# A change to a kernel

A Trainium2 kernel in raw Bass. Each change is traced through the code before it is run; then its result is given, and at the end why.

## The inputs

From the reference program:

~~~python
kernel_name = 'mk_decoder_postln_d2_seqx_r8_03e50f'
~~~

The reference program's inputs, by name, type and shape:

~~~text
x: float32 [128, 64, 128]
ctx_1024: float32 [128, 64, 128]
mask_Bx1xS2_if1: int32 [128, 1, 64]
L0_attn_Wq: float32 [128, 128]
L0_attn_Wk: float32 [128, 128]
L0_attn_Wv: float32 [256, 128]
L0_attn_Wg: float32 [256, 128]
L0_attn_Wgk1: float32 [32, 128]
L0_attn_Wgk2: float32 [128, 32]
L0_attn_bgk2: float32 [128]
L0_attn_Wout: float32 [128, 256]
L0_attn_rms_w: float32 [64]
L0_xattn_Wq: float32 [128, 128]
L0_xattn_bq: float32 [128]
L0_xattn_Wk: float32 [128, 128]
L0_xattn_bk: float32 [128]
L0_xattn_Wo: float32 [128, 128]
L0_xattn_bo: float32 [128]
L0_ffn_w_gate: float32 [512, 128]
L0_ffn_w_up: float32 [512, 128]
L0_ffn_w_down: float32 [128, 512]
L1_attn_W_attn: float32 [128, 384]
L1_attn_b_attn: float32 [384]
L1_attn_W_proj: float32 [128, 128]
L1_attn_b_proj: float32 [128]
L1_attn_temperature: float32 [1]
L1_xattn_Wq: float32 [128, 128]
L1_xattn_Wk: float32 [128, 128]
L1_xattn_Wv: float32 [128, 128]
L1_xattn_Wo: float32 [128, 128]
L1_ffn_base_w: float32 [128, 128]
L1_ffn_base_b: float32 [128]
L1_ffn_lora_A: float32 [128, 8]
L1_ffn_lora_B: float32 [8, 8, 128]
L1_ffn_router_w: float32 [8, 128]
L1_ffn_router_b: float32 [8]
~~~

## The kernel

This version passes the check below. Parts that the changes do not touch are left out, as marked.

~~~python
from contextlib import ExitStack
import numpy as np
import concourse.bass as bass
from concourse import mybir
SUBLAYERS = 6
NSEQ, SEQ, D = 128, 64, 128
P = 128
TILE = 2 * SEQ
NT = NSEQ * SEQ // TILE
G = 4
NG = NT // G
GW = G * TILE
H, HD = 16, 8
OH = H // 2
QH = H // 4
GH, GDK, GDV = 4, 32, 64
LEVELS = 6
HALF = SEQ // 2
# ... lines 19 to 21 left out
E, R = 8, 8
LN_EPS = 1e-5
# ... lines 24 to 33 left out
X = mybir.AxisListType.X
# ... lines 35 to 57 left out
    rows = np.zeros((P, 2, 32), np.float32)
# ... lines 59 to 84 left out
def back(g, p, t, k):
    groups, t = (t - k) // G, (t - k) % G
    g, p = g + groups, (p + groups) % 2
    if isinstance(g, int) and not 0 <= g < NG:
        return None
    return g, p, t
def drive(eng, early, halves, lag, peel=2):
    if not isinstance(halves, tuple):
        halves = (halves,)
    for part in range(G * len(halves)):
        early(0, 0, part)
    def group(g, p, last=False):
# ... lines 97 to 116 left out
    def new(self, *names):
        for n in names:
            self.sems[n] = self.nc.alloc_semaphore(name=f"{self.tag}_{n}")
# ... lines 120 to 126 left out
    def await_nth(self, eng, name, g, n, per):
        eng.wait_ge(self.sems[name], g * per + n)
# ... lines 129 to 131 left out
    def free_group(self, eng, name, g, per, turn=2):
        if not (isinstance(g, int) and g < turn):
            eng.wait_ge(self.sems[name], (g - turn) * per + per)
    def free_last(self, eng, name, g, t, k):
        if isinstance(g, int) and g * G + t < k:
            return
        eng.wait_ge(self.sems[name], g * G + (t + 1 - k))
# ... lines 139 to 144 left out
def tokens(sh, g, t=0, n=G):
    return sh.xs[:, bass.ds(g * GW + t * TILE, n * TILE)]
def vector_norm_tile(nc, eng, sh, b, c, g, p, t, out_ps):
    c.await_tile(eng, "out_done", g, t)
    if t == 0:
        c.free_group(eng, "norm", g, 1, turn=2)
    nc.vector.tensor_tensor(b.h[:, p, t, :], out_ps[:, t * D:(t + 1) * D], tokens(sh, g, t, 1), ALU.add) \
        .then_inc(c["h"], 1)
    vector_stats(nc, eng, b, c, g, p, t)
# ... lines 154 to 159 left out
    c.await_tile(eng, "stats", g, G - 1)
    nc.vector.tensor_tensor(b.dm[:, :], st[:, :, 1], st[:, :, 4], ALU.subtract).then_inc(c["moments"], 1)
    nc.vector.tensor_tensor(b.sm[:, :], st[:, :, 1], st[:, :, 4], ALU.add).then_inc(c["moments"], 1)
    nc.vector.tensor_tensor(b.sv[:, :], st[:, :, 2], st[:, :, 5], ALU.add).then_inc(c["moments"], 1)
    c.await_nth(eng, "moments", g, 3, 7)
    nc.vector.tensor_tensor(b.dm2[:, :], b.dm[:, :], b.dm[:, :], ALU.mult).then_inc(c["moments"], 1)
    nc.vector.tensor_scalar(b.mean[:, p, :], b.sm[:, :], 0.5, None, ALU.mult).then_inc(c["moments"], 1)
# ... lines 167 to 172 left out
def scalar_norm_group(nc, eng, sh, b, c, g, p):
    c.await_nth(eng, "moments", g, 7, 7)
    nc.scalar.activation(b.lnv[:, p, :], b.ve[:, p, :], ACT.Ln).then_inc(c["lnv"], 1)
    c.await_nth(eng, "lnv", g, 1, 1)
    c.free_group(eng, "newton", g, 4)
    nc.scalar.activation(b.rs0[:, p, :], b.lnv[:, p, :], ACT.Exp, scale=-0.5).then_inc(c["rs0"], 1)
# ... lines 179 to 190 left out
        last = nc.vector.tensor_scalar(tokens(sh, g, t, 1), b.h[:, p, t, :], b.mean[:, p, t:t + 1],
                                       b.rstd[:, p, t:t + 1], ALU.subtract, ALU.mult)
    last.then_inc(c["norm"], 1)
def pool_fetch(nc, eng, sh, b, c, g, p, bias=None):
    c.free_group(eng, "xT_done", g, 1)
    nc.gpsimd.tensor_copy(b.xg[:, p, :], tokens(sh, g)).then_inc(c["xg"], 1)
    if bias is not None:
        x = tokens(sh, g).rearrange("q (t d) -> q t d", d=D)
        nc.gpsimd.tensor_tensor(x, x, bias.unsqueeze(1).to_broadcast([P, G, D]), ALU.add) \
            .then_inc(c["xr"], 1)
def tensor_xT(nc, eng, sh, b, c, g, p, bank):
    c.await_nth(eng, "xg", g, 1, 1)
    for t in range(G):
        last = nc.tensor.transpose(bank[:, t * TILE:(t + 1) * TILE],
                                   b.xg[:, p, t * D:(t + 1) * D], sh.ident[:, :])
    last.then_inc(c["xT_done"], 1)
def scalar_xT(nc, eng, b, c, g, p, bank):
    c.await_nth(eng, "xT_done", g, 1, 1)
    nc.scalar.activation(b.xT[:, p, :], bank[:, :], ACT.Copy).then_inc(c["xT"], 1)
def common_buffers(sb, b):
    b.xg = sb("xg", [P, 2, GW], F32)
    b.xT = sb("xT", [P, 2, GW], F32)
    b.h = sb("h", [P, 2, G, D], F32)
    b.stats = sb("stats", [P, 2, G, 6], F32)
    b.mean = sb("mean", [P, 2, G], F32)
    b.ve = sb("ve", [P, 2, G], F32)
    b.dm, b.sm, b.sv, b.dm2, b.vn = (sb(n, [P, G], F32) for n in ("dm", "sm", "sv", "dm2", "vn"))
    b.rstd = sb("rstd", [P, 2, G], F32)
# ... lines 219 to 223 left out
COMMON_SEMS = ("xg", "xr", "xT_done", "xT", "out_done", "h", "stats", "moments", "lnv", "rs0", "newton", "norm")
def norm_buffers(sb, b):
    b.h = sb("h", [P, 2, G, D], F32)
    b.stats = sb("stats", [P, 2, G, 6], F32)
    b.dm, b.sm, b.sv, b.dm2, b.v1, b.v2, b.vv, b.shift = (
        sb(n, [P, G], F32) for n in ("dm", "sm", "sv", "dm2", "v1", "v2", "vv", "shift"))
    b.rstd = sb("rstd", [P, 2, G], F32)
    b.nshift = sb("nshift", [P, 2, G], F32)
# ... lines 232 to 234 left out
    c.await_tile(eng, "out_done", g, t)
    c.free_tile(eng, "norm", g, t)
# ... lines 237 to 244 left out
    c.await_tile(eng, "stats", g, G - 1)
    nc.gpsimd.tensor_tensor(b.dm[:, :], st[:, :, 1], st[:, :, 4], ALU.subtract).then_inc(c["rstd"], 1)
    nc.gpsimd.tensor_tensor(b.sm[:, :], st[:, :, 1], st[:, :, 4], ALU.add).then_inc(c["rstd"], 1)
    nc.gpsimd.tensor_tensor(b.sv[:, :], st[:, :, 2], st[:, :, 5], ALU.add).then_inc(c["rstd"], 1)
    c.await_nth(eng, "rstd", g, 3, NORM_OPS)
    nc.gpsimd.tensor_tensor(b.dm2[:, :], b.dm[:, :], b.dm[:, :], ALU.mult).then_inc(c["rstd"], 1)
    nc.gpsimd.tensor_scalar(b.v1[:, :], b.sv[:, :], 1.0 / D, LN_EPS, ALU.mult, ALU.add).then_inc(c["rstd"], 1)
    c.await_nth(eng, "rstd", g, 4, NORM_OPS)
    hold(eng, c)
    nc.gpsimd.tensor_scalar(b.v2[:, :], b.dm2[:, :], half / 2.0 / D, 1.0, ALU.mult, ALU.mult).then_inc(c["rstd"], 1)
    c.await_nth(eng, "rstd", g, 6, NORM_OPS)
    nc.gpsimd.tensor_tensor(b.vv[:, :], b.v1[:, :], b.v2[:, :], ALU.add).then_inc(c["rstd"], 1)
    c.await_nth(eng, "rstd", g, 7, NORM_OPS)
    c.free_group(eng, "norm", g, G)
    nc.gpsimd.tensor_tensor(b.rstd[:, p, :], b.vv[:, :], sh.neg_half[:, :], ALU.pow).then_inc(c["rstd"], 1)
    c.await_nth(eng, "rstd", g, 8, NORM_OPS)
    nc.gpsimd.tensor_tensor(b.shift[:, :], b.sm[:, :], b.rstd[:, p, :], ALU.mult).then_inc(c["rstd"], 1)
    c.await_nth(eng, "rstd", g, 9, NORM_OPS)
    hold(eng, c)
    nc.gpsimd.tensor_scalar(b.nshift[:, p, :], b.shift[:, :], -0.5, 1.0, ALU.mult, ALU.mult).then_inc(c["rstd"], 1)
# ... lines 265 to 270 left out
def tensor_scores(nc, S, still, spread, start=True, stop=True):
# ... lines 272 to 284 left out
    pp = t % 2
    c.await_tile(eng, "scores", g, t)
    m = mx[:, pp, :].rearrange("q (r j) -> q r j", j=QH)
    nc.vector.tensor_reduce(m, quads(S), X, ALU.max).then_inc(c["mx"], 1)
    c.await_tile(eng, "mx", g, t)
# ... lines 290 to 292 left out
def attention_over_keys(nc, sh, kind, a):
    causal = kind == "causal"
    masked = kind == "masked"
    with ExitStack() as ctx:
        b = Shared()
        def sb(name, shape, dt=F32):
            return ctx.enter_context(nc.sbuf_tensor(f"{kind}_{name}", shape, dt))
        def bank(name, n=1):
            return ctx.enter_context(nc.psum_tensor(f"{kind}_{name}", [P, n * 512], F32))
        norm_buffers(sb, b)
        b.xg = sb("xg", [P, 2, GW])
        b.xT = sb("xT", [P, 2, GW])
# ... lines 305 to 311 left out
        mx = sb("mx", [P, 2, H])
# ... lines 313 to 320 left out
            ones = sb("ones", [P, P])
# ... lines 322 to 331 left out
        S = bank("S", 4)
        T, E_ = bank("T"), bank("E")
        OB = [bank("O0"), bank("O1")]
# ... lines 335 to 339 left out
        loads = [(wq[:, :], a["wq"]), (wk[:, :], a["wk"]), (wo[:, :], a["wo"]), (wv[:, :], a["wv"]),
                 (heads[:, :], sh.dram["quad_heads"]), (sum_rows[:, :, :], sh.dram["sum_rows"])]
# ... lines 342 to 349 left out
        NW = 16 * len(loads)
# ... lines 351 to 391 left out
            def slot(g, p, t):
                if (n := back(g, p, t, 3)) and n[2] == G - 1:
                    pool_moments(nc, pool, sh, b, c, n[0], n[1])
# ... lines 395 to 413 left out
            def turn_x(g, p):
                if causal:
                    c.free_group(pe, "v", g, 2, turn=1)
                else:
                    c.await_nth(pe, "kT", g, 1, 1)
                c.await_nth(pe, "xg", g, 1, 1)
                for t in range(G):
                    last = nc.tensor.transpose(E_[:, t * TILE:(t + 1) * TILE], b.xg[:, p, t * D:(t + 1) * D],
                                               sh.ident[:, :])
                last.then_inc(c["xT_done"], 1)
# ... lines 424 to 570 left out
                nc.vector.tensor_scalar(bv_all[:, :], ones[:, :], bv[:, 0:1], None, ALU.mult).then_inc(c["prep"], 1)
                nc.vector.reciprocal(qscale[:, :], temp[:, :]).then_inc(c["prep"], 1)
                nc.vector.tensor_copy(bias_left[:, :], bias_left_f[:, :]).then_inc(c["prep"], 1)
                nc.vector.tensor_copy(bias_right[:, :], bias_right_f[:, :]).then_inc(c["prep"], 1)
                dve.wait_ge(c["prep"], 4)
                nc.vector.tensor_scalar(bq[:, :], bq[:, :], qscale[:, 0:1], None, ALU.mult).then_inc(c["prep"], 1)
# ... lines 577 to 581 left out
                nc.vector.tensor_copy(mask_f[:, :], mask_i[:, :]).then_inc(c["prep"], 1)
# ... lines 583 to 594 left out
            def slot(g, p, t):
                if n := back(g, p, t, 3):
                    weighted(*n)
                if n := back(g, p, t, 0):
                    vector_softmax_in(nc, dve, c, S, mx, pe_in, n[0], n[2])
                if n := back(g, p, t, 3):
                    gg, p2, tt = n
                    if tt == 0:
                        c.await_nth(dve, "xr" if causal else "xg", gg, 1, 1)
                    vector_residual(nc, dve, sh, b, c, gg, p2, tt, OB[tt % 2][:, 2 * P:2 * P + D])
            drive(dve, lambda g, p, part: None, (lambda g, p, t: None, slot), 3, peel=4)
def attention_over_queries(nc, sh, a):
    with ExitStack() as ctx:
        b = Shared()
        def sb(name, shape, dt=F32):
            return ctx.enter_context(nc.sbuf_tensor(f"cross_{name}", shape, dt))
        def bank(name, n=1):
            return ctx.enter_context(nc.psum_tensor(f"cross_{name}", [P, n * 512], F32))
        norm_buffers(sb, b)
        b.xg = sb("xg", [P, 2, GW])
        b.xT = sb("xT", [P, 2, GW])
# ... lines 616 to 624 left out
        mx = sb("mx", [P, 2, H])
# ... lines 626 to 628 left out
        sums, rinv = sb("sums", [P, 2, H]), sb("rinv", [P, 2, H])
        oT = sb("oT", [P, 2, 2, SEQ])
        S = bank("S", 4)
        E_ = bank("E")
        OB = bank("O", 2)
        OUT = bank("OUT")
# ... lines 635 to 639 left out
        loads = [(wq[:, :], a["wq"]), (wk[:, :], a["wk"]), (wo[:, :], a["wo"]),
                 (heads[:, :], sh.dram["quad_heads"]),
                 (bq[:, :], a["bq"].rearrange("(n a) -> n a", a=1)), (bk[:, :], a["bk"].rearrange("(n a) -> n a", a=1)),
                 (bo[:, :], a["bo"].rearrange("(a n) -> a n", a=1).to_broadcast([P, D]))]
        NW = 16 * len(loads)
# ... lines 645 to 797 left out
            nc.vector.tensor_scalar(bq[:, :], bq[:, :], qscale[:, 0:1], None, ALU.mult).then_inc(c["prep"], 1)
# ... lines 799 to 804 left out
                c.await_tile(dve, "sums", g, t)
# ... lines 806 to 814 left out
            def slot(g, p, t):
                if n := back(g, p, t, 0):
                    vector_softmax_in(nc, dve, c, S, mx, pe_in, n[0], n[2])
                if n := back(g, p, t, 3):
                    gg, p2, tt = n
                    if tt == 0:
                        c.await_nth(dve, "xr", gg, 1, 1)
                    vector_residual(nc, dve, sh, b, c, gg, p2, tt, OUT[:, tt * D:(tt + 1) * D])
                if n := back(g, p, t, 1):
                    scale_values(*n)
# ... lines 825 to 830 left out
def gated_linear_attention(nc, sh, a):
    with ExitStack() as ctx:
        b = Shared()
        def sb(name, shape, dt=F32):
            return ctx.enter_context(nc.sbuf_tensor(f"gla_{name}", shape, dt))
        def bank(name, n=1):
            return ctx.enter_context(nc.psum_tensor(f"gla_{name}", [P, n * 512], F32))
        VW = GH * GDV
        b.xg, b.xT = sb("xg", [P, 2, GW]), sb("xT", [P, 2, GW])
# ... lines 840 to 872 left out
        OB, OUT = bank("OB"), bank("OUT")
# ... lines 874 to 880 left out
        UP, FINE, LOW, AT, R = LEVELS - 2, 2, LEVELS - 1, LEVELS, 5
# ... lines 882 to 991 left out
        def _(pe):
# ... lines 993 to 998 left out
            def turn_x(g, p):
                c.await_nth(pe, "xg", g, 1, 1)
                if g >= 1:
                    c.await_nth(pe, "ex", g - 1, G, G)
                for t in range(G):
                    last = nc.tensor.transpose(EA[:, t * TILE:(t + 1) * TILE],
                                               b.xg[:, p, t * D:(t + 1) * D], sh.ident[:, :])
                last.then_inc(c["xT_done"], 1)
# ... lines 1007 to 1023 left out
            def decay_sums(g, p, t):
                for s_ in range(2):
                    rows = slice(s_ * SEQ, (s_ + 1) * SEQ)
# ... lines 1027 to 1029 left out
            def gram(g, p, i):
                free_back(pe, "at", g, i, AT, 1)
                for level in range(LEVELS):
# ... lines 1033 to 1038 left out
                    for t in range(2):
                        for s_ in range(2):
                            for h in range(GH):
                                rows = slice(h * GDK, (h + 1) * GDK)
# ... lines 1043 to 1053 left out
            def mix(g, p, i):
                await_pair(pe, "at", g, i, AT, AT)
                free_back(pe, "o", g, i, 1, 1)
                for t in range(2):
                    for h in range(GH):
                        for s_ in range(2):
                            rows = slice(s_ * SEQ, (s_ + 1) * SEQ)
# ... lines 1061 to 1064 left out
            def turn(g, i, bank_):
# ... lines 1066 to 1136 left out
        def _(act):
# ... lines 1138 to 1141 left out
            def inputs(g, p):
                c.await_nth(act, "xT_done", g, 1, 1)
                c.free_group(act, "vg_done", g, G)
                nc.scalar.activation(b.xT[:, p, :], EA[:, :], ACT.Copy).then_inc(c["xT"], 1)
# ... lines 1146 to 1167 left out
            def gates(g, p):
                c.await_nth(act, "vg", g, G, G)
                c.free_group(act, "yg", g, 2)
                nc.scalar.activation(gate[:, p, :, :], vg[:, p, :, VW:], ACT.Silu).then_inc(c["gate"], 1)
                nc.scalar.preload_act_table_set("natural_log_exp_and_others")
# ... lines 1173 to 1181 left out
            def cross(g, i):
                await_pair(act, "gram", g, i, 1, 1)
                free_back(act, "o_done", g, i, 1, 2)
                for s_ in range(2):
                    rows = slice(s_ * SEQ, s_ * SEQ + HALF)
# ... lines 1187 to 1189 left out
            def outputs(g, p, i):
                await_pair(act, "o_done", g, i, 1, 1)
                if i == 0:
                    c.free_group(act, "y", g, 2)
                nc.scalar.activation(o[:, p, 2 * i:2 * i + 2, :], OB[:, :].rearrange("q (t n) -> q t n", n=VW), ACT.Copy) \
                    .then_inc(c["o"], 1)
# ... lines 1196 to 1200 left out
            def turned(g, i, bank_):
                await_pair(act, "yT_done", g, i, 1, 1)
                free_pair(act, "out_done", g, i, 1, 1)
                nc.scalar.activation(yT[:, i, :, :], bank_[:, :].rearrange("q (t n) -> q t n", n=VW), ACT.Copy) \
                    .then_inc(c["yT"], 1)
            def normalise(g, p, t):
                c.await_nth(act, "rstd", g, 4, 4)
                nc.scalar.activation(tokens(sh, g, t, 1), b.h[:, p, t, :], ACT.Identity,
                                     bias=b.nshift[:, p, t:t + 1], scale=b.rstd[:, p, t:t + 1]).then_inc(c["norm"], 1)
# ... lines 1210 to 1255 left out
        def _(dve):
# ... lines 1257 to 1292 left out
            def place(g, p, i):
# ... lines 1294 to 1306 left out
                base = (LEVELS - 2) * HALF
# ... lines 1308 to 1324 left out
            def refine_roots(g):
# ... lines 1326 to 1331 left out
                c.await_nth(dve, "r", g, 4, R)
                c.free_group(dve, "y", g, 2, turn=1)
                nc.vector.tensor_tensor(rs[:, :], r3[:, :], r0[:, :], ALU.mult).then_inc(c["r"], 1)
            def scaled(g, p, i):
                c.await_nth(dve, "r", g, R, R)
# ... lines 1337 to 1342 left out
            def residual(g, p, i):
                if i == 0:
                    c.free_group(dve, "norm", g, G)
                await_pair(dve, "out_done", g, i, 1, 1)
# ... lines 1347 to 1350 left out
                for t in (2 * i, 2 * i + 1):
                    nc.vector.bn_stats(b.stats[:, p, t, :], b.h[:, p, t, :]).then_inc(c["stats"], 1)
            def moments(g, p):
                c.await_nth(dve, "stats", g, G, G)
                c.free_group(dve, "rstd", g, 4)
                for t in range(G):
                    nc.vector.bn_aggr(b.mv[:, p, t, :], b.stats[:, p, t, :]).then_inc(c["moments"], 1)
# ... lines 1358 to 1384 left out
def quantised_ffn(nc, sh, a):
    with ExitStack() as ctx:
        b = Shared()
        def sb(name, shape, dt=F32):
            return ctx.enter_context(nc.sbuf_tensor(f"ffn_{name}", shape, dt))
        def bank(name, dt=F32):
            return ctx.enter_context(nc.psum_tensor(f"ffn_{name}", [P, 512 if dt == F32 else 1024], dt))
# ... lines 1392 to 1395 left out
        neg_half = sb("neg_half", [P, G])
# ... lines 1397 to 1402 left out
        ones = sb("ones", [P, P])
        ident = sb("ident", [P, P], F16)
# ... lines 1405 to 1407 left out
        xp, xr = sb("xp", [P, 2, GW]), sb("xr", [P, 2, GW])
# ... lines 1409 to 1414 left out
        XT, HT = bank("XT", F16), bank("HT", F16)
        OUT = [bank("OUT0"), bank("OUT1")]
# ... lines 1417 to 1422 left out
        loads = [(w[0][:, :], a["w_gate_T"]), (w[1][:, :], a["w_up_T"]),
                 (w[2][:, :].rearrange("q (n d) -> q n d", n=NCH), a["w_down_T"].rearrange("(n q) d -> q n d", q=P))]
        NW = 16 * len(loads)
# ... lines 1426 to 1428 left out
        def _(sp):
            for dst, src in loads:
                sp.dma_start(dst, src).then_inc(c["weights"], 16)
            sp.wait_ge(c["weights"], NW)
        @block.gpsimd
        def _(pool):
            nc.gpsimd.memset(ones[:, :], 1.0).then_inc(c["ones"], 1)
            nc.gpsimd.memset(back_off[:, :], -HALF_OFFSET).then_inc(c["ones"], 1)
            nc.gpsimd.memset(neg_half[:, :], -0.5).then_inc(c["ones"], 1)
            pool.wait_ge(c["ones"], 3)
            pool.wait_ge(c["prep"], 1)
            def early(g, p, part):
                if part == 0:
# ... lines 1442 to 1455 left out
                    nc.gpsimd.tensor_scalar(xr[:, p, :], xp[:, p, :], 1.0, ROUND_HALF, ALU.mult, ALU.add) \
                        .then_inc(c["xr"], 1)
# ... lines 1458 to 1466 left out
            def quantise_inner(g, p, t):
# ... lines 1468 to 1470 left out
                nc.gpsimd.tensor_scalar(hr[:, t % 2, :], hh[:, t % 2, :], hs[:, p, t:t + 1], ROUND_HALF,
                                        ALU.mult, ALU.add).then_inc(c["hr"], 1)
# ... lines 1473 to 1477 left out
            def norm_scales(g, p):
                c.await_nth(pool, "moments", g, G, G)
# ... lines 1480 to 1484 left out
                nc.gpsimd.tensor_tensor(b.rstd[:, p, :], b.ve[:, p, :], neg_half[:, :], ALU.pow).then_inc(c["rstd"], 1)
# ... lines 1486 to 1492 left out
            def slot(g, p, t):
                if n := back(g, p, t, 1):
                    quantise_inner(*n)
                if (n := back(g, p, t, 3)) and n[2] == G - 1:
                    norm_scales(n[0], n[1])
            drive(pool, early, slot, 3, peel=4)
        @block.tensor
        def _(pe):
            pe.wait_ge(c["ones"], 3)
            pe.wait_ge(c["wabs"], 3)
            nc.tensor.matmul(WS[:, 0:3], ones[:, :], wabs[:, :], start=True, stop=True).then_inc(c["wsum"], 1)
            pe.wait_ge(c["prep"], 1)
            def early(g, p, part):
                if part == 2:
                    c.await_nth(pe, "xr", g, 1, 1)
                    c.free_group(pe, "xqT", g, 1, turn=1)
                    for t in range(G):
                        last = nc.tensor.transpose(XT[:, t * P:(t + 1) * P],
                                                   low_half(xr[:, p, t * D:(t + 1) * D]), ident[:, :])
                    last.then_inc(c["xqT_done"], 1)
            def slot(g, p, t):
                if n := back(g, p, t, 0):
                    gg, pp, tt = n
# ... lines 1516 to 1520 left out
                if n := back(g, p, t, 2):
# ... lines 1522 to 1533 left out
                    last.then_inc(c["out_done"], 1)
            drive(pe, early, slot, 2, peel=4)
        @block.scalar
        def _(act):
            nc.scalar.preload_act_table_set("silu_and_others")
            act.wait_ge(c["ones"], 3)
            def early(g, p, part):
                if part == 2:
                    c.await_nth(act, "xqT_done", g, 1, 1)
                    c.free_group(act, "gu", g, 2 * G)
                    nc.scalar.activation(xqT[:, p, :], XT[:, 0:GW], ACT.Identity, bias=back_off[:, 0:1]) \
                        .then_inc(c["xqT"], 1)
            def normalise(g, p):
                c.await_nth(act, "rstd", g, 4, 4)
                for t in range(G):
                    last = nc.scalar.activation(tokens(sh, g, t, 1), b.h[:, p, t, :], ACT.Identity,
                                                bias=b.nshift[:, p, t:t + 1], scale=b.rstd[:, p, t:t + 1])
                last.then_inc(c["norm"], 1)
            def slot(g, p, t):
                if n := back(g, p, t, 0):
                    gg, pp, tt = n
# ... lines 1555 to 1558 left out
                    nc.scalar.activation(sg[:, tt % 2, :], GB[tt % 2][:, :], ACT.Silu,
                                         scale=gs[:, pp, tt:tt + 1]).then_inc(c["sg"], 1)
# ... lines 1561 to 1570 left out
        def _(dve):
            dve.wait_ge(c["weights"], NW)
# ... lines 1573 to 1575 left out
            nc.vector.tensor_copy(ident[:, :], sh.ident[:, :]).then_inc(c["wprep"], 1)
# ... lines 1577 to 1580 left out
            nc.vector.reciprocal(wscale[:, :], wmean[:, :]).then_inc(c["wprep"], 1)
# ... lines 1582 to 1585 left out
            for i in range(3):
                nc.vector.tensor_scalar(wr[i][:, :], w[i][:, :], wscale[:, i:i + 1], ROUND, ALU.mult, ALU.add) \
# ... lines 1588 to 1593 left out
            for i in range(3):
                last = nc.vector.tensor_scalar(wi[i][:, :], w[i][:, :], ROUND, None, ALU.subtract)
            last.then_inc(c["prep"], 1)
            def early(g, p, part):
# ... lines 1598 to 1602 left out
                nc.vector.tensor_reduce(am0[:, p, :], tokens(sh, g).rearrange("q (t d) -> q t d", d=D), X, ALU.max,
# ... lines 1604 to 1608 left out
                nc.vector.reciprocal(xs_[:, p, :], am[:, p, :]).then_inc(c["xscale"], 1)
            def gate_up(g, p, t):
                c.await_tile(dve, "sg", g, t)
                c.await_nth(dve, "gu", 2 * g, 2 * t + 2, G)
                c.free_last(dve, "hr", g, t, 2)
                nc.vector.tensor_tensor(hh[:, t % 2, :], UB[t % 2][:, :], sg[:, t % 2, :], ALU.mult) \
                    .then_inc(c["hh"], 1)
            def largest(g, p, t):
                c.await_tile(dve, "hh", g, t)
                nc.vector.tensor_reduce(hm[:, p, t:t + 1], hh[:, t % 2, :], X, ALU.max, apply_absolute_value=True) \
                    .then_inc(c["hm"], 1)
            def scale_inner(g, p, t):
                s = slice(t, t + 1)
# ... lines 1622 to 1628 left out
                nc.vector.reciprocal(hs[:, p, s], h3[:, p, s]).then_inc(c["hscale"], 1)
            def residual(g, p, t):
                c.await_tile(dve, "out_done", g, t)
                c.await_tile(dve, "ho", g, t)
                if t == 0:
                    c.free_group(dve, "norm", g, 1)
                nc.vector.scalar_tensor_tensor(b.h[:, p, t, :], OUT[t % 2][:, t * D:(t + 1) * D],
                                               ho[:, p, t:t + 1], tokens(sh, g, t, 1), ALU.mult, ALU.add) \
                    .then_inc(c["h"], 1)
            def stats(g, p, t):
                c.await_tile(dve, "h", g, t)
                nc.vector.bn_stats(b.stats[:, p, t, :], b.h[:, p, t, :]).then_inc(c["stats"], 1)
            def moments(g, p):
                c.await_tile(dve, "stats", g, G - 1)
                c.free_group(dve, "rstd", g, 4)
                hold(dve, c)
                for t in range(G):
                    nc.vector.bn_aggr(b.mv[:, p, t, :], b.stats[:, p, t, :]).then_inc(c["moments"], 1)
            def slot(g, p, t):
                cur, out = back(g, p, t, 1), back(g, p, t, 3)
                if cur:
                    gate_up(*cur)
                if out:
                    residual(*out)
                if cur:
                    largest(*cur)
                if out:
                    stats(*out)
                if cur:
                    scale_inner(*cur)
                if out and out[2] == G - 1:
                    moments(out[0], out[1])
            drive(dve, early, slot, 3, peel=4)
def lora_mixture(nc, sh, a):
    with ExitStack() as ctx:
# ... lines 1664 to 1691 stand in the diff
                sp.dma_start(dst, src).then_inc(c["weights"], 16)
# ... lines 1693 to 1796 stand in the diff
    quantised_ffn(nc, sh, {k[7:]: v for k, v in d.items() if k.startswith("L0_ffn_")})
def run_mixture(nc, sh, d):
    lora_mixture(nc, sh, {k[7:]: v for k, v in d.items() if k.startswith("L1_ffn_")})
def decoder(nc, d, out, sublayers=SUBLAYERS):
    sh = Shared()
    sh.dram = d
    with ExitStack() as ctx:
        sh.xs = ctx.enter_context(nc.sbuf_tensor("xs", [P, NT * D], F32))
        sh.ident = ctx.enter_context(nc.sbuf_tensor("ident_sb", [P, P], F32))
        sh.neg_half = ctx.enter_context(nc.sbuf_tensor("neg_half", [P, G], F32))
        x_in = d["x"].rearrange("(t s) k d -> (s k) t d", s=2)
        x_out = out.rearrange("(t s) k d -> (s k) t d", s=2)
        with ExitStack() as c1:
            loaded = c1.enter_context(nc.semaphore("loaded"))
            block = c1.enter_context(nc.Block())
            @block.sync
            def _(sp):
                for n in range(8):
                    sp.dma_start(sh.xs[:, n * 8 * D:(n + 1) * 8 * D].rearrange("q (t d) -> q t d", d=D),
                                 x_in[:, n * 8:(n + 1) * 8, :]).then_inc(loaded, 16)
                sp.dma_start(sh.ident[:, :], d["ident"]).then_inc(loaded, 16)
                sp.wait_ge(loaded, 9 * 16)
            @block.gpsimd
            def _(pool):
                nc.gpsimd.memset(sh.neg_half[:, :], -0.5)
        for n in SEQUENCE[:sublayers]:
            n(nc, sh, d)
        with ExitStack() as c1:
            stored = c1.enter_context(nc.semaphore("stored"))
            block = c1.enter_context(nc.Block())
            @block.sync
            def _(sp):
                for n in range(8):
                    sp.dma_start(x_out[:, n * 8:(n + 1) * 8, :],
# ... lines 1831 to 1837 left out
def run_causal(nc, sh, d):
    w, bias = d["L1_attn_W_attn"], d["L1_attn_b_attn"]
    attention_over_keys(nc, sh, "causal", dict(
        wq=w[:, 0:D], wk=w[:, D:2 * D], wv=d["L1_attn_Wv_parity"], wo=d["L1_attn_W_proj"],
        bq=bias[0:D], bk=bias[D:2 * D], bv=bias[2 * D:3 * D], bo=d["L1_attn_b_proj"],
# ... lines 1843 to 1851 left out
def lay_out(inputs):
    a = {k: np.asarray(v) for k, v in inputs.items()}
    ctx = a.pop("ctx_1024")
    a["ctx_T"] = ctx.reshape(NSEQ * SEQ, D).T
# ... lines 1856 to 1867 left out
def kernel(**inputs):
# ... lines 1869 to 1880 left out
~~~

## The check

Each version is built for the chip and then run in the instruction-level simulator with its race detector on. The run must end, and the outputs must be finite and agree with the reference within bounds. A version can fail by a data race, a semaphore race, a deadlock, NaN or inf, wrong values, a read of memory that it has not written, or a refusal by the build. The simulator fills memory that was never written with NaN and refuses most reads of bytes that still belong to an earlier tile. The race detector takes semaphore waits and drains, with what follows from them, as order. Queue order serves between TensorE's matmuls and transposes, except in the row-tile case below; on another engine it does not order a compute instruction's write after an earlier compute instruction's read, whatever the distance. It also counts as data races, when nothing orders them, two engines on one PSUM bank and 32-partition quadrant, reads included; two matmuls from different row tiles of one tiling mode into one bank and quadrant; and two Pool instructions in which different Q7 cores both read or both write the same 16 partitions, the cores being counted from each operand's start partition. A wait on an engine's compute instruction covers its earlier compute instructions. Most reads of SBUF or PSUM bytes last written under another tensor's name are refused, padding included.

## Change 1, to the kernel above

~~~diff
--- before.py
+++ after.py
@@ -1664,28 +1664,42 @@
         b = Shared()
         def sb(name, shape, dt=F32):
             return ctx.enter_context(nc.sbuf_tensor(f"mix_{name}", shape, dt))
-        def bank(name):
-            return ctx.enter_context(nc.psum_tensor(f"mix_{name}", [P, 512], F32))
-        common_buffers(sb, b)
-        base = sb("base", [P, D])
-        small = sb("small", [P, E + R])
-        lora = sb("lora", [E * R, D])
-        base_b, router_b = sb("base_b", [P, D]), sb("router_b", [P, E])
-        lg, lg2, ee = sb("lg", [P, G, E]), sb("lg2", [P, G, E]), sb("ee", [P, G, E])
-        mx, esum, rm = sb("mx", [P, G]), sb("esum", [P, G]), sb("rm", [P, G])
+        def bank(name, n=1):
+            return ctx.enter_context(nc.psum_tensor(f"mix_{name}", [P, n * 512], F32))
+        W = E + R
+        xT = sb("xT", [P, 4, GW])
+        b.h = sb("h", [P, 2, G, D])
+        b.stats, b.mv = sb("stats", [P, 2, G, 6]), sb("mv", [P, 2, G, 2])
+        b.ve, b.rstd, b.shift, b.nshift = (sb(n, [P, 2, G]) for n in ("ve", "rstd", "shift", "nshift"))
+        weights, small = sb("weights", [P, D]), sb("small", [P, W])
+        lora = sb("lora", [P, D])
+        b3, rest1, rest2, part = (sb(n, [3, D + E]) for n in ("b3", "rest1", "rest2", "part"))
+        cut0, cut1, cut2 = (sb(n, [3, D + E], BF16) for n in ("cut0", "cut1", "cut2"))
+        bias, ones = sb("bias", [3, 2, D], BF16), sb("ones", [3, P], BF16)
+        small_bias = sb("small_bias", [3, G, W], BF16)
+        mx, esum, rm = (sb(n, [P, G]) for n in ("mx", "esum", "rm"))
+        lg, ee = sb("lg", [P, G, E]), sb("ee", [P, G, E])
         gt = sb("gt", [P, G, E], BF16)
-        outer = sb("outer", [P, 2, G, E, R])
-        outerT = sb("outerT", [E * R, 2, GW])
-        EA, EB, EC = bank("EA"), bank("EB"), bank("EC")
-        OUT = [bank("OUT0"), bank("OUT1")]
+        outer = sb("outer", [P, 2, G, E * R])
+        outerT = sb("outerT", [P, 2, 2, TILE])
+        OUT = [bank(f"OUT{i}", 2) for i in range(2)]
+        SM = [bank(f"SM{i}") for i in range(2)]
+        XT, OT = bank("XT"), bank("OT")
         c = Counts(ctx, nc, "mix")
-        c.new(*COMMON_SEMS, "weights", "prep", "small", "lg", "lg2", "ee", "route", "outer", "outerT_done", "outerT")
+        c.new("weights", "zeros", "split", "scaled", "xT_done", "xT", "small", "mx", "lg", "ee", "route", "outer",
+              "outerT_done", "outerT", "out_done", "h", "stats", "moments", "rstd", "norm")
         block = ctx.enter_context(nc.Block())
-        loads = [(base[:, :], a["base_w_T"]), (small[:, 0:E], a["router_w_T"]), (small[:, E:], a["lora_A"]),
-                 (lora[:, :], a["lora_B"].rearrange("e r n -> (e r) n")),
-                 (base_b[:, :], a["base_b"].rearrange("(a n) -> a n", a=1).to_broadcast([P, D])),
-                 (router_b[:, :], a["router_b"].rearrange("(a n) -> a n", a=1).to_broadcast([P, E]))]
+        loads = [(b3[:, 0:D], a["base_b"].rearrange("(a n) -> a n", a=1).to_broadcast([3, D])),
+                 (b3[:, D:], a["router_b"].rearrange("(a n) -> a n", a=1).to_broadcast([3, E])),
+                 (weights[:, :], a["base_w_T"]), (small[:, 0:E], a["router_w_T"]), (small[:, E:], a["lora_A"]),
+                 (lora[0:E * R, :], a["lora_B"].rearrange("e r n -> (e r) n")),
+                 (lora[E * R:P, :], a["lora_B"].rearrange("e r n -> (e r) n"))]
         NW = 16 * len(loads)
+        def logits_of(g):
+            return SM[g % 2][:, 0:G * W].rearrange("q (t n) -> q t n", n=W)
+        def free(eng, name, g, per, turn):
+            if g >= turn:
+                eng.wait_ge(c[name], (g - turn + 1) * per)
         @block.sync
         def _(sp):
             for dst, src in loads:
@@ -1693,104 +1707,179 @@
             sp.wait_ge(c["weights"], NW)
         @block.gpsimd
         def _(pool):
-            pool.wait_ge(c["weights"], NW)
-            def early(g, p, part):
-                if part == 0:
-                    pool_fetch(nc, pool, sh, b, c, g, p, base_b[:, :])
-            drive(pool, early, lambda g, p, t: None, 0)
+            nc.gpsimd.memset(ones[:, :], 1.0).then_inc(c["zeros"], 1)
+            pool.wait_ge(c["zeros"], 1)
+            nc.gpsimd.memset(small_bias[:, :, :], 0.0).then_inc(c["zeros"], 1)
+            pool.wait_ge(c["zeros"], 2)
+            def norm_scales(g, p):
+                c.await_nth(pool, "moments", g, G, G)
+                free(pool, "norm", g, G, 2)
+                nc.gpsimd.tensor_scalar(b.ve[:, p, :], b.mv[:, p, :, 1], 1.0, LN_EPS, ALU.mult, ALU.add) \
+                    .then_inc(c["rstd"], 1)
+                c.await_nth(pool, "rstd", g, 1, 4)
+                nc.gpsimd.tensor_tensor(b.rstd[:, p, :], b.ve[:, p, :], sh.neg_half[:, :], ALU.pow) \
+                    .then_inc(c["rstd"], 1)
+                c.await_nth(pool, "rstd", g, 2, 4)
+                nc.gpsimd.tensor_tensor(b.shift[:, p, :], b.mv[:, p, :, 0], b.rstd[:, p, :], ALU.mult) \
+                    .then_inc(c["rstd"], 1)
+                c.await_nth(pool, "rstd", g, 3, 4)
+                nc.gpsimd.tensor_scalar(b.nshift[:, p, :], b.shift[:, p, :], -1.0, 1.0, ALU.mult, ALU.mult) \
+                    .then_inc(c["rstd"], 1)
+            for g in range(NG):
+                norm_scales(g, g % 2)
         @block.tensor
         def _(pe):
-            pe.wait_ge(c["prep"], 1)
-            def early(g, p, part):
-                if part == 0:
-                    c.free_group(pe, "xT", g, 1, turn=1)
-                    tensor_xT(nc, pe, sh, b, c, g, p, EA)
-                if part == 1:
-                    c.await_nth(pe, "xT", g, 1, 1)
-                    c.free_group(pe, "outer", g, 1, turn=1)
-                    for t in range(G):
-                        last = nc.tensor.matmul(EB[:, t * (E + R):(t + 1) * (E + R)],
-                                                b.xT[:, p, t * TILE:(t + 1) * TILE], small[:, :],
-                                                start=True, stop=True)
-                    last.then_inc(c["small"], 1)
-                if part == 3:
-                    c.await_nth(pe, "outer", g, 1, 1)
-                    c.free_group(pe, "outerT", g, 1, turn=1)
-                    for t in range(G):
-                        last = nc.tensor.matmul(EC[0:E * R, t * TILE:(t + 1) * TILE],
-                                                outer[:, p, t, :, :].rearrange("q e r -> q (e r)"), sh.ident[:, :],
-                                                start=True, stop=True)
-                    last.then_inc(c["outerT_done"], 1)
-            def slot(g, p, t):
-                if n := back(g, p, t, 0):
-                    gg, pp, tt = n
-                    c.await_nth(pe, "outerT", gg, 1, 1)
-                    c.free_last(pe, "h", gg, tt, 2)
-                    nc.tensor.matmul(OUT[tt % 2][:, tt * D:(tt + 1) * D], b.xT[:, pp, tt * TILE:(tt + 1) * TILE], base[:, :],
+            pe.wait_ge(c["weights"], NW)
+            pe.wait_ge(c["zeros"], 2)
+            pe.wait_ge(c["split"], 10)
+            pe.wait_ge(c["scaled"], 1)
+            def turn_x(g):
+                free(pe, "xT", g, 1, 1)
+                for t in range(G):
+                    last = nc.tensor.transpose(XT[:, t * TILE:(t + 1) * TILE], tokens(sh, g, t, 1), sh.ident[:, :])
+                last.then_inc(c["xT_done"], 1)
+            def routes(g):
+                c.await_nth(pe, "xT", g, 1, 1)
+                free(pe, "outer", g, 1, 2)
+                nc.tensor.matmul(SM[g % 2][:, 0:G * W], ones[:, :], small_bias[:, :, :].rearrange("q t n -> q (t n)"),
+                                 start=True, stop=False)
+                for t in range(G):
+                    last = nc.tensor.matmul(SM[g % 2][:, t * W:(t + 1) * W], xT[:, g % 4, t * TILE:(t + 1) * TILE],
+                                            small[:, :], start=False, stop=t == G - 1)
+                last.then_inc(c["small"], 1)
+            def turn_outer(g, p):
+                c.await_nth(pe, "outer", g, 1, 1)
+                free(pe, "outerT", g, 1, 1)
+                for i in range(2):
+                    last = nc.tensor.matmul(OT[:, i * TILE:(i + 1) * TILE],
+                                            outer[:, p, 2 * i:2 * i + 2, :].rearrange("q t n -> q (t n)"),
+                                            sh.ident[:, :], start=True, stop=True)
+                last.then_inc(c["outerT_done"], 1)
+            def outputs(g, p):
+                free(pe, "h", g, 1, 2)
+                out = OUT[g % 2]
+                for i in range(2):
+                    nc.tensor.matmul(out[:, i * 512:i * 512 + 2 * D], ones[:, :], bias[:, :, :].rearrange("q t n -> q (t n)"),
                                      start=True, stop=False)
-                    nc.tensor.matmul(OUT[tt % 2][:, tt * D:(tt + 1) * D], outerT[:, pp, tt * TILE:(tt + 1) * TILE],
-                                     lora[:, :], start=False, stop=True).then_inc(c["out_done"], 1)
-            drive(pe, early, slot, 0)
+                for t in range(G):
+                    at = t % 2 * 512 + t // 2 * D
+                    nc.tensor.matmul(out[:, at:at + D], xT[:, g % 4, t * TILE:(t + 1) * TILE], weights[:, :],
+                                     start=False, stop=False)
+                c.await_nth(pe, "outerT", g, 1, 1)
+                for t in range(G):
+                    rows, at = slice((t % 2) * E * R, (t % 2 + 1) * E * R), t % 2 * 512 + t // 2 * D
+                    last = nc.tensor.matmul(out[:, at:at + D], outerT[rows, p, t // 2, :], lora[rows, :],
+                                            start=False, stop=t >= 2)
+                last.then_inc(c["out_done"], 1)
+            for g in range(-3, NG):
+                if g >= 0:
+                    turn_outer(g, g % 2)
+                if g + 3 < NG:
+                    turn_x(g + 3)
+                if g >= 0:
+                    outputs(g, g % 2)
+                if 0 <= g + 2 < NG:
+                    routes(g + 2)
         @block.scalar
         def _(act):
             nc.scalar.preload_act_table_set("natural_log_exp_and_others")
-            def early(g, p, part):
-                if part == 0:
-                    c.free_group(act, "out_done", g, G)
-                    scalar_xT(nc, act, b, c, g, p, EA)
-                if part == 2:
-                    c.await_nth(act, "lg2", g, 1, 1)
-                    nc.scalar.activation(ee[:, :, :], lg2[:, :, :], ACT.Exp).then_inc(c["ee"], 1)
-                if part == 3:
-                    c.await_nth(act, "outerT_done", g, 1, 1)
-                    c.free_group(act, "out_done", g, G)
-                    nc.scalar.activation(outerT[:, p, :], EC[0:E * R, :], ACT.Copy).then_inc(c["outerT"], 1)
-            def slot(g, p, t):
-                if (n := back(g, p, t, 1)) and n[2] == G - 1:
-                    scalar_norm_group(nc, act, sh, b, c, n[0], n[1])
-            drive(act, early, slot, 1)
+            def inputs(g):
+                c.await_nth(act, "xT_done", g, 1, 1)
+                free(act, "out_done", g, 1, 4)
+                nc.scalar.activation(xT[:, g % 4, :], XT[:, :], ACT.Copy).then_inc(c["xT"], 1)
+            def exponentials(g):
+                c.await_nth(act, "lg", g, 1, 1)
+                nc.scalar.activation(ee[:, :, :], lg[:, :, :], ACT.Exp).then_inc(c["ee"], 1)
+            def turned(g, p):
+                c.await_nth(act, "outerT_done", g, 1, 1)
+                free(act, "out_done", g, 1, 2)
+                nc.scalar.activation(outerT[:, p, :, :].rearrange("q i n -> q (i n)"), OT[:, 0:2 * TILE], ACT.Copy) \
+                    .then_inc(c["outerT"], 1)
+            def normalise(g, p):
+                c.await_nth(act, "rstd", g, 4, 4)
+                for t in range(G):
+                    nc.scalar.activation(tokens(sh, g, t, 1), b.h[:, p, t, :], ACT.Identity,
+                                         bias=b.nshift[:, p, t:t + 1], scale=b.rstd[:, p, t:t + 1]).then_inc(c["norm"], 1)
+            for g in range(-3, NG + 2):
+                if 0 <= g < NG:
+                    turned(g, g % 2)
+                if 0 <= g + 1 < NG:
+                    exponentials(g + 1)
+                if g + 3 < NG:
+                    inputs(g + 3)
+                if g >= 2:
+                    normalise(g - 2, g % 2)
         @block.vector
         def _(dve):
             dve.wait_ge(c["weights"], NW)
-            nc.vector.tensor_scalar(lora[:, :], lora[:, :], 2.0, None, ALU.mult).then_inc(c["prep"], 1)
-            def early(g, p, part):
-                logits = EB[:, 0:G * (E + R)].rearrange("q (t n) -> q t n", n=E + R)
-                R_ = 4
-                if part == 1:
-                    c.await_nth(dve, "small", g, 1, 1)
-                    nc.vector.tensor_tensor(lg[:, :, :], logits[:, :, 0:E],
-                                            router_b[:, :].unsqueeze(1).to_broadcast([P, G, E]), ALU.add) \
-                        .then_inc(c["lg"], 1)
-                    c.await_nth(dve, "lg", g, 1, 1)
-                    nc.vector.tensor_reduce(mx[:, :], lg[:, :, :], X, ALU.max).then_inc(c["route"], 1)
-                    c.await_nth(dve, "route", g, 1, R_)
-                    nc.vector.tensor_tensor(lg2[:, :, :], lg[:, :, :], mx[:, :].unsqueeze(2).to_broadcast([P, G, E]),
-                                            ALU.subtract).then_inc(c["lg2"], 1)
-                if part == 2:
-                    c.await_nth(dve, "ee", g, 1, 1)
-                    nc.vector.tensor_reduce(esum[:, :], ee[:, :, :], X, ALU.add).then_inc(c["route"], 1)
-                    c.await_nth(dve, "route", g, 2, R_)
-                    nc.vector.reciprocal(rm[:, :], esum[:, :]).then_inc(c["route"], 1)
-                    c.await_nth(dve, "route", g, 3, R_)
-                    nc.vector.tensor_tensor(gt[:, :, :], ee[:, :, :], rm[:, :].unsqueeze(2).to_broadcast([P, G, E]),
-                                            ALU.mult).then_inc(c["route"], 1)
-                    c.await_nth(dve, "route", g, 4, R_)
-                    c.free_group(dve, "outerT_done", g, 1)
-                    nc.vector.tensor_tensor(outer[:, p, :, :, :],
-                                            logits[:, :, E:].unsqueeze(2).to_broadcast([P, G, E, R]),
-                                            gt[:, :, :].unsqueeze(3).to_broadcast([P, G, E, R]),
-                                            ALU.mult).then_inc(c["outer"], 1)
-            def slot(g, p, t):
-                if n := back(g, p, t, 0):
-                    gg, pp, tt = n
-                    if tt == 0:
-                        c.await_nth(dve, "xr", gg, 1, 1)
-                    vector_norm_tile(nc, dve, sh, b, c, gg, pp, tt, OUT[tt % 2])
-                    if tt == G - 1:
-                        vector_moments(nc, dve, b, c, gg, pp)
-                if (n := back(g, p, t, 1)) and n[2] == G - 1:
-                    vector_norm_group(nc, dve, sh, b, c, n[0], n[1])
-            drive(dve, early, slot, 1)
+            nc.vector.tensor_copy(cut0[:, :], b3[:, :]).then_inc(c["split"], 1)
+            nc.vector.tensor_scalar(lora[:, :], lora[:, :], 2.0, None, ALU.mult).then_inc(c["scaled"], 1)
+            dve.wait_ge(c["split"], 1)
+            nc.vector.tensor_tensor(rest1[:, :], b3[:, :], cut0[:, :], ALU.subtract).then_inc(c["split"], 1)
+            dve.wait_ge(c["split"], 2)
+            nc.vector.tensor_copy(cut1[:, :], rest1[:, :]).then_inc(c["split"], 1)
+            dve.wait_ge(c["split"], 3)
+            nc.vector.tensor_tensor(rest2[:, :], rest1[:, :], cut1[:, :], ALU.subtract).then_inc(c["split"], 1)
+            dve.wait_ge(c["split"], 4)
+            nc.vector.tensor_copy(cut2[:, :], rest2[:, :]).then_inc(c["split"], 1)
+            nc.vector.tensor_scalar(part[:, :], cut0[:, :], sh.ident[0:3, 0:1], None, ALU.mult).then_inc(c["split"], 1)
+            dve.wait_ge(c["split"], 6)
+            nc.vector.scalar_tensor_tensor(rest1[:, :], cut1[:, :], sh.ident[0:3, 1:2], part[:, :], ALU.mult, ALU.add) \
+                .then_inc(c["split"], 1)
+            dve.wait_ge(c["split"], 7)
+            nc.vector.scalar_tensor_tensor(b3[:, :], cut2[:, :], sh.ident[0:3, 2:3], rest1[:, :], ALU.mult, ALU.add) \
+                .then_inc(c["split"], 1)
+            dve.wait_ge(c["split"], 8)
+            dve.wait_ge(c["zeros"], 2)
+            nc.vector.tensor_copy(bias[:, :, :], b3[:, 0:D].unsqueeze(1).to_broadcast([3, 2, D])).then_inc(c["split"], 1)
+            nc.vector.tensor_copy(small_bias[:, :, 0:E], b3[:, D:].unsqueeze(1).to_broadcast([3, G, E])) \
+                .then_inc(c["split"], 1)
+            def logits(g):
+                c.await_nth(dve, "small", g, 1, 1)
+                x = logits_of(g)[:, :, 0:E]
+                nc.vector.tensor_reduce(mx[:, :], x, X, ALU.max).then_inc(c["mx"], 1)
+                c.await_nth(dve, "mx", g, 1, 1)
+                nc.vector.tensor_tensor(lg[:, :, :], x, mx[:, :].unsqueeze(2).to_broadcast([P, G, E]), ALU.subtract) \
+                    .then_inc(c["lg"], 1)
+            def gates(g, p):
+                c.await_nth(dve, "ee", g, 1, 1)
+                nc.vector.tensor_reduce(esum[:, :], ee[:, :, :], X, ALU.add).then_inc(c["route"], 1)
+                c.await_nth(dve, "route", g, 1, 3)
+                nc.vector.reciprocal(rm[:, :], esum[:, :]).then_inc(c["route"], 1)
+                c.await_nth(dve, "route", g, 2, 3)
+                nc.vector.tensor_tensor(gt[:, :, :], ee[:, :, :], rm[:, :].unsqueeze(2).to_broadcast([P, G, E]), ALU.mult) \
+                    .then_inc(c["route"], 1)
+                c.await_nth(dve, "route", g, 3, 3)
+                free(dve, "outerT_done", g, 1, 2)
+                nc.vector.tensor_tensor(
+                    outer[:, p, :, :].rearrange("q j (e r) -> q j e r", r=R),
+                    logits_of(g)[:, :, E:].unsqueeze(2).to_broadcast([P, G, E, R]),
+                    gt[:, :, :].unsqueeze(3).to_broadcast([P, G, E, R]), ALU.mult).then_inc(c["outer"], 1)
+            def residual(g, p):
+                c.await_nth(dve, "out_done", g, 1, 1)
+                free(dve, "norm", g, G, 2)
+                nc.vector.tensor_tensor(b.h[:, p, :, :].rearrange("q (b a) d -> q a b d", a=2),
+                                        OUT[p][:, :].rearrange("q (a n) -> q a n", n=512)[:, :, 0:2 * D]
+                                        .rearrange("q a (b d) -> q a b d", d=D),
+                                        tokens(sh, g).rearrange("q (b a d) -> q a b d", a=2, d=D), ALU.add) \
+                    .then_inc(c["h"], 1)
+                c.await_nth(dve, "h", g, 1, 1)
+                for t in range(G):
+                    nc.vector.bn_stats(b.stats[:, p, t, :], b.h[:, p, t, :]).then_inc(c["stats"], 1)
+            def moments(g, p):
+                c.await_nth(dve, "stats", g, G, G)
+                free(dve, "rstd", g, 4, 2)
+                for t in range(G):
+                    nc.vector.bn_aggr(b.mv[:, p, t, :], b.stats[:, p, t, :]).then_inc(c["moments"], 1)
+            for g in range(-1, NG + 1):
+                if g + 1 < NG:
+                    logits(g + 1)
+                if g >= 1:
+                    residual(g - 1, (g - 1) % 2)
+                if g + 1 < NG:
+                    gates(g + 1, (g + 1) % 2)
+                if g >= 1:
+                    moments(g - 1, (g - 1) % 2)
 def run_gla(nc, sh, d):
     gated_linear_attention(nc, sh, {k[8:]: v for k, v in d.items() if k.startswith("L0_attn_")})
 def run_ffn(nc, sh, d):
~~~

### Trace

1. Hunks.
- Hunk 1: `lora_mixture` buffers. `xT` has 4 slots; `lora` is [128, D], loaded twice; new `b3`, `rest1/2`, `part`, `cut0..2`, `bias`, `ones`, `small_bias`. PSUM: `OUT` 2×2 banks, `SM` 2, `XT`, `OT`, 8 banks in all. New semaphores, seven loads, helper `free`.
- Hunk 2: Pool loses `pool_fetch` and gains memsets and `norm_scales`; PE, ACT and DVE become unrolled loops over g, with NG = 64/4 = 16; biases enter through K=3 matmuls.

2. Prologue. Does the split rebuild the bias? `split` counts: cut0 1, rest1 2, cut1 3, rest2 4, cut2 5, part 6, rest1 7, b3 8, bias 9, small_bias 10. PE waits for 10. Row r of `b3` becomes cut_r through `sh.ident[0:3, r]`, exact in bf16, and `ones` sums the three rows. The rewrite of `rest1` follows `split>=6`, covering its read at 4; the rewrite of `b3` follows 7, covering reads at 1 and 2. `small_bias` is zeroed by Pool, and DVE writes it after `zeros>=2`. `lora` is scaled after `weights` and read after `scaled>=1`. All DVE operands start at partition 0.

3. Can the loops deadlock? PE order: turn_x(0); turn_x(1), routes(0); turn_x(2), routes(1); then turn_outer(g), turn_x(g+3), outputs(g), routes(g+2). ACT: inputs 0; inputs 1; exp 0, inputs 2; then turned(g), exp(g+1), inputs(g+3), normalise(g-2). DVE: logits(g+1), residual(g-1), gates(g+1), moments(g-1).
- turn_x(2) needs xT>=2 from inputs(1), available. turn_outer(0) needs gates(0), which needs exp(0), logits(0), routes(0).
- Middle, g=5: turn_outer(5) needs gates(5) (DVE trip 4), which needs exp(5) (ACT trip 4) and residual(3), which needs outputs(3) and normalise(1) (ACT trip 3). turn_x(8) needs inputs(7), ACT trip 4, which waits out_done>=4 (outputs(3)). outputs(5) needs h>=4 (DVE trip 4) and turned(5), the first item of ACT trip 5, behind normalise(2), which needs moments(2), DVE trip 3. routes(7) needs inputs(7) and outer>=6.
- Last: DVE trip 16 does residual(15) and moments(15); ACT trip 17 does normalise(15) with p = 17%2 = 1 = 15%2. Every wait points to an earlier trip.

4. Single-slot buffers.
- `mx`, `lg`: logits(g+1) comes after gates(g) waited ee>=g+1, which covers exp(g)'s read of `lg`, and through `lg>=g+1` the DVE read of `mx`.
- `ee`: exp(g+1) waits lg>=g+2; that increment follows gates(g) on DVE, and a wait covers earlier instructions of that engine.
- `esum`, `rm`: read by route 2 and route 3 of group g, both awaited on DVE.
- `gt`: read by outer(g), rewritten in gates(g+1) after ee>=g+2, which follows lg>=g+2, incremented after outer(g). The chain closes it.

5. Two-slot buffers.
- `b.h[p]` in residual(g): `norm>=(g-1)*4` covers normalise(g-2); bn_stats(g-2) was awaited in moments(g-2), which also frees it.
- `stats[p]`: bn_aggr(g-2) read it; the wait on h(g) covers that earlier DVE instruction.
- `mv`: `rstd>=(g-1)*4`. Pool's `rstd`, `nshift`: `norm>=(g-1)*4`. `ve`, `shift`: earlier reads were awaited on Pool. Pool operands start at partition 0 with 128 partitions.
- `outer[p]`: `outerT_done>=g-1`. `outerT[p]`: `out_done>=g-1`. `xT[g%4]`: `out_done>=g-3` covers outputs(g-4) and the earlier routes(g-4).
- `tokens(g)`: turn_x(g) reads, residual(g) reads, normalise(g) writes after rstd, moments, stats, h. That chain reaches back to both readers.

6. PSUM between engines. `XT`: `xT>=g`. `OT`: `outerT>=g`. `SM[g%2]`: routes(g) waits outer>=g-1, DVE's last read for g-2; DVE reads SM(g) after small(g). `OUT[g%2]`: `h>=g-1`. Each bank has one reading engine.

7. Accumulation. routes: one `start=True` over columns 0:64, then adds into 16-column pieces whose bits are set. outputs: `start=True` once per bank, i=0 columns 0:256, i=1 columns 512:768. at = 0, 512, 128, 640 for t = 0..3. Bank 0 holds tiles 0, 2; bank 1 tiles 1, 3. `stop=t>=2` marks the last in each bank. Residual view: PSUM [a, b] is tile 2b+a, and `(b a)` on h and tokens gives the same index. Each AP has three free dims. turn_outer's second `start=True` clears bits only and nothing accumulates there. OT partitions 0:64 hold tile 2i, 64:128 tile 2i+1, matching `outerT[rows, p, t // 2]`, and both halves of `lora` hold lora_B.

8. Row tiles. Do two row tiles of one mode meet in one bank? The Trainium skill, "PSUM — Partial Sum Buffer", states that different row tiles may not access one bank at once. The K=64 matmuls use rows 0:64 for even t (bank 0) and 64:128 for odd t (bank 1), and parity is fixed, so each bank sees one 64-row tile. The K=3 matmuls all start at row 0 and the K=128 ones span the array.

9. A harder point on the same rule: queue order serves TensorE except across row tiles of one tiling mode into one bank and quadrant. In bank 1 the K=128 matmul at 512:640 precedes the K=64 matmul from rows 64:128 on the same bytes. Between them stands `c.await_nth(pe, "outerT", g, 1, 1)`, which covers turn_outer(g) but not the outputs matmuls of g. The bias matmul (row 0, K=3) also writes bank 1 before the rows 64:128 one. These belong to different tiling modes, while the stated race is between row tiles of one mode, so queue order applies by that wording. In the other direction, the next writes into that bank (g+2) wait h>=g+1, which follows out_done(g).

10. Does out_done cover both row tiles? `last` is t=3, rows 64:128; t=2 ran on rows 0:64. The Trainium skill, "TensorE: Matmul & The Clock Gate", states that matmuls finish in program order, and a wait covers earlier instructions of the engine. Reading bank 0 is therefore ordered.

11. Legality and written bytes. bf16 × bf16 and fp32 × fp32 pairs only, though mixed within one accumulation group into fp32 PSUM. Transposing straight from `tokens` uses a static slice since g is an int. lhsT and rhs share start partition 64. DVE takes one PSUM input per instruction. All read PSUM columns (SM 0:64, OT 0:256, OUT 0:256 per bank, XT whole) are written first on 128 partitions. The norm follows the ffn pattern: nshift = -mean·rstd. `base_b` is now added once in PSUM in place of `xr`, and `router_b` once in SM.

12. Forecast. No certain fault emerges. The riskiest access is the rows 64:128 lora matmul accumulating into bank 1 after matmuls of other modes; `at = t % 2 * 512 + t // 2 * D` keeps the two 64-row tiles in separate banks. A race report there or a builder refusal over mixed precision remains possible, but a pass is expected.

Verdict before the run: it passes the check (chance of passing: 72 in 100).

### Result

The version passed the check. It also gave the right result on a Trainium2 chip.

## Why change 1 passed

A near version failed with a data race:

~~~text
PsumBankConflict: PSUM bank conflict (core 0): PE WRITE(mix_OUT0) and the earlier PE WRITE(mix_OUT0) both use PSUM bank 0, partitions 0-31, and nothing orders them: the earlier instruction is PE instruction #14454 and engine PE is only synchronized with PE instructions through #14443. PSUM collision: two Tensor Engine matmuls from different row tiles (stationary operands at SBUF partitions 0 and 64, tiling mode 64x128) write the same PSUM bank quadrant (partitions 0-127 and 0-127) without ordering. The PE array runs different row tiles of one tiling mode concurrently; on trn2 this is NRT error 1004 (PSUM_COLLISION) at 4 or more fp32 columns per matmul and silently wrong sums at 1-2 columns.
[cut]
~~~

From that version to this one:

~~~diff
--- before.py
+++ after.py
@@ -1763,12 +1763,12 @@
                                      start=True, stop=False)
                 for t in range(G):
-                    at = t // 2 * 512 + t % 2 * D
+                    at = t % 2 * 512 + t // 2 * D
                     nc.tensor.matmul(out[:, at:at + D], xT[:, g % 4, t * TILE:(t + 1) * TILE], weights[:, :],
                                      start=False, stop=False)
                 c.await_nth(pe, "outerT", g, 1, 1)
-                for t in (0, 3, 1, 2):
-                    rows, at = slice((t % 2) * E * R, (t % 2 + 1) * E * R), t // 2 * 512 + t % 2 * D
+                for t in range(G):
+                    rows, at = slice((t % 2) * E * R, (t % 2 + 1) * E * R), t % 2 * 512 + t // 2 * D
                     last = nc.tensor.matmul(out[:, at:at + D], outerT[rows, p, t // 2, :], lora[rows, :],
-                                            start=False, stop=t in (1, 2))
+                                            start=False, stop=t >= 2)
                 last.then_inc(c["out_done"], 1)
             for g in range(-3, NG):
@@ -1859,7 +1859,8 @@
                 c.await_nth(dve, "out_done", g, 1, 1)
                 free(dve, "norm", g, G, 2)
-                nc.vector.tensor_tensor(b.h[:, p, :, :].rearrange("q (i t) d -> q i (t d)", i=2),
-                                        OUT[p][:, :].rearrange("q (i n) -> q i n", n=512)[:, :, 0:2 * D],
-                                        tokens(sh, g).rearrange("q (i n) -> q i n", i=2), ALU.add) \
+                nc.vector.tensor_tensor(b.h[:, p, :, :].rearrange("q (b a) d -> q a b d", a=2),
+                                        OUT[p][:, :].rearrange("q (a n) -> q a n", n=512)[:, :, 0:2 * D]
+                                        .rearrange("q a (b d) -> q a b d", d=D),
+                                        tokens(sh, g).rearrange("q (b a d) -> q a b d", a=2, d=D), ALU.add) \
                     .then_inc(c["h"], 1)
                 c.await_nth(dve, "h", g, 1, 1)
~~~

The weakest place is the last loop of `outputs`, where the K=64 lora matmuls take their stationary operand from `outerT[rows, p, t // 2, :]`, with `rows` starting at partition 0 for even t and 64 for odd t. These are two row tiles of one tiling mode. The rule stands in the check and in the message, and the Trainium skill, "PSUM — Partial Sum Buffer", agrees: different row tiles may not access one bank at once, and software must synchronise them.

The line `at = t % 2 * 512 + t // 2 * D` ties the bank to the parity of t. It gives 0, 512, 128, 640, so of these K=64 matmuls bank 0 receives only those whose operands lie on partitions 0:64, and bank 1 only those on 64:128. The residual view `(b a)` follows the same layout.

The near version had `at = t // 2 * 512 + t % 2 * D`, giving 0, 128, 512, 640. Tiles 0 and 1 then share bank 0 from different row tiles. The order `(0, 3, 1, 2)` only puts one matmul between them, and no wait. The message names `mix_OUT0`, bank 0, stationary operands at partitions 0 and 64, mode 64x128; the pair is likely t=0 and t=1. The passing version also gave the right result on a chip.

The trace in hindsight. Step 8 decided it, with the offsets counted in step 7: each bank sees one 64-row tile. The last sentence of step 3, "Every wait points to an earlier trip", is false: `turned(g)` waits for `turn_outer(g)`, and `outputs(g)` waits for `turned(g)`, all in trip g. Those waits point to earlier items of the same trip, so its finding that the loops end still holds. The result settles the two doubts of step 12: the check reported no race between the rows 64:128 matmul and the earlier matmuls of other modes in bank 1 (step 9), and the build accepted bf16 and fp32 matmuls in one accumulation group (step 11). Step 9 rested on the wording of the check alone. Step 11 listed the mixed group without a rule for it.

To carry over. When a change packs K=64 matmuls whose operands start at partitions 0 and 64, compute the PSUM bank and 32-partition quadrants of each output and confirm that no bank and quadrant receives both row tiles of one tiling mode without a semaphore wait or a drain between them; reordering the issue does not order them.
